# A change to a kernel

A Trainium2 kernel in raw Bass. Each change is traced through the code before it is run; then its result is given, and at the end why.

## The inputs

From the reference program:

~~~python
kernel_name = 'mk_flamingo_gated_d1_seqx_r4_1e1a6c'
~~~

The reference program's inputs, by name, type and shape:

~~~text
x: float32 [8, 256, 512]
ctx_2048: float32 [8, 256, 512]
g_xattn: float32 [1]
g_ffn: float32 [1]
L0_xattn_theta_w: float32 [128, 256]
L0_xattn_theta_b: float32 [128]
L0_xattn_phi_w: float32 [128, 256]
L0_xattn_phi_b: float32 [128]
L0_xattn_g_w: float32 [128, 256]
L0_xattn_g_b: float32 [128]
L0_xattn_ln_gamma: float32 [128, 512]
L0_xattn_ln_beta: float32 [128, 512]
L0_xattn_out_w: float32 [256, 128]
L0_xattn_out_b: float32 [256]
L0_ffn_w1: float32 [2048, 512]
L0_ffn_w2: float32 [2048, 512]
L0_ffn_w3: float32 [512, 2048]
~~~

## The kernel

This version passes the check below.

~~~python
from contextlib import ExitStack
import concourse.bass as bass
from concourse import mybir
F32 = mybir.dt.float32
BF16 = mybir.dt.bfloat16
F32R = mybir.dt.float32r
ALU = mybir.AluOpType
ACT = mybir.ActivationFunctionType
AX_X = mybir.AxisListType.X
P = 128
ROUND = 1.5 * 2.0 ** 23
LN_EPS = 1e-5
RMS_EPS = 1e-6
QUANT_EPS = 1e-5
QMAX = 127.0
class Tally:
    def __init__(self, sem):
        self.sem, self.n = sem, 0
    def inc(self, ins):
        ins.then_inc(self.sem, 1)
        self.n += 1
    def wait(self, eng):
        eng.wait_ge(self.sem, self.n)
def gated_cross_attention_bitffn(nc, x, ctx_in, gates_in, biases_in, theta_wt, phi_wt, g_wt, gamma, beta, out_wt, w1t, w2t, w3t,
                                 out):
    B, D, T = x.shape
    L = theta_wt.shape[1]
    FF = w1t.shape[1]
    DH = D // P
    TC = T // P
    NT = B * DH
    NU = NT // 2
    KI = T // P
    KF = FF // P
    FC = FF // 512
    WCOLS = KI * FF
    WCH = WCOLS // 4
    WP = WCOLS // 8
    HF = FF // 2
    assert L == P and D == 2 * P and T == 512 and B == 8 and FC == 4 and KF * T == WCOLS
    x_v = x.rearrange("b (h p) t -> b p h t", p=P)
    c_v = ctx_in.rearrange("b (h p) t -> b p h t", p=P)
    out_v = out.rearrange("b (h p) t -> p (b h) t", p=P)
    w_views = [w1t.rearrange("(k p) f -> p k f", p=P), w2t.rearrange("(k p) f -> p k f", p=P),
               w3t.rearrange("(k p) o -> p k o", p=P)]
    with ExitStack() as ctx:
        def sb(name, shape, dt=F32):
            return ctx.enter_context(nc.sbuf_tensor(name, shape, dt))
        def ps(name, shape, dt=F32):
            return ctx.enter_context(nc.psum_tensor(name, shape, dt))
        def sem(name):
            return ctx.enter_context(nc.semaphore(name))
        stage = sb("stage", [P, 2 * WCOLS])
        wq = sb("wq", [P, 3 * WCOLS], BF16)
        x2 = sb("x2", [P, NT * T])
        c_sb = sb("c_sb", [P, 2, DH, T])
        xn = sb("xn", [P, DH, T])
        th = sb("th", [P, 2, T], F32R)
        ph = sb("ph", [P, 2, T], F32R)
        gs = sb("gs", [P, 2, T])
        prob = sb("prob", [P, 2, TC, T])
        probT = sb("probT", [P, 2, T])
        hn = sb("hn", [P, T])
        theta_w = sb("theta_w", [P, DH, L])
        phi_w = sb("phi_w", [P, DH, L])
        g_w = sb("g_w", [P, DH, L])
        out_w = sb("out_w", [P, D])
        gam = sb("gam", [P, T])
        bet = sb("bet", [P, T])
        biases = sb("biases", [P, 3 + DH])
        gates = sb("gates", [P, 2])
        tg = sb("tg", [P, 2])
        ident = sb("ident", [P, P])
        identb = sb("identb", [P, P], BF16)
        avg = sb("avg", [P, P])
        neground = sb("neground", [P, 1])
        neghalf = sb("neghalf", [P, 2])
        xst = sb("xst", [P, DH, 6])
        xmv = sb("xmv", [P, DH, 2])
        xve = sb("xve", [P, DH])
        xrs = sb("xrs", [P, DH])
        nmax = sb("nmax", [P, TC])
        esum = sb("esum", [P, TC])
        rsum = sb("rsum", [P, TC])
        tst = sb("tst", [P, 6])
        tmv = sb("tmv", [P, 2])
        tsc = sb("tsc", [P, 8])
        wsum = sb("wsum", [P, 3, 8])
        wpart = sb("wpart", [P, 1])
        wmt = sb("wmt", [P, 1])
        winv = sb("winv", [P, 1])
        fk = sb("fk", [P, 3])
        y_even = sb("y_even", [P, 2, T])
        fst_u = sb("fst", [P, 2, 2, 6])
        fmv_u = sb("fmv", [P, 2, 2, 2])
        fsc_u = sb("fsc", [P, 2, 12, 2])
        s12 = sb("s12", [P, 2, 2, 2])
        m2 = sb("m2", [P, 2])
        ssq = sb("ssq", [P, 2])
        hsc = sb("hsc", [P, 8])
        dq = sb("dq", [P, 4])
        S1 = WCOLS
        y_sb = [y_even, stage[:, S1:S1 + WP].rearrange("p (k t) -> p k t", k=2)]
        xq = stage[:, S1 + WP:S1 + WP + T].bitcast(BF16)
        xT = [stage[:, S1 + WP + (1 + k) * T:S1 + WP + (2 + k) * T].bitcast(BF16) for k in range(2)]
        sil = [stage[:, S1 + WP + (3 + k) * T:S1 + WP + (4 + k) * T] for k in range(3)]
        h_sb = [stage[:, S1 + (4 + 2 * k) * WP:S1 + (6 + 2 * k) * WP] for k in range(2)]
        hq = [prob[:, k, 0:2].rearrange("p a t -> p (a t)").bitcast(BF16) for k in range(2)]
        hT = [prob[:, k, 2:4].rearrange("p a t -> p (a t)").bitcast(BF16) for k in range(2)]
        xo = [stage[:, 4 * WP + k * T:4 * WP + (k + 1) * T] for k in range(2)]
        junk = xn[:, :, :].rearrange("p h t -> p (h t)")
        banks = [ps(f"bank{n}", [P, 512]) for n in range(8)]
        b_th, b_ph, b_g, b_tx, b_at, b_st = banks[0], banks[1], banks[2], banks[3], banks[6], banks[7]
        b_pt = [banks[4], banks[5]]
        def b_sc(i, c):
            return banks[(4, 5, 6, 2)[c] if i == 0 else (0, 1, 0, 2)[c]]
        b_dn = [banks[3], banks[7]]
        pair0, pair1, pair2 = (banks[0], banks[1]), (banks[2], banks[6]), (banks[4], banks[5])
        def up_banks(n):
            if n < 8:
                return (pair0, pair0, pair2, pair0, pair2, pair1, pair0, pair2)[n]
            return (pair0, pair2, pair1)[(n - 8) % 3]
        (consts_loaded, theta_w_loaded, phi_w_loaded, g_w_loaded, small_loaded, ident_made, gates_ready, xvar_ready, xrstd_ready, xn_ready, cb_made,
         xc_made, proj_done, th_ready, ph_ready, g_ready, thl_ready, phl_ready, sc_done, smax_ready, exp_done, rsum_ready,
         pnorm_ready, pT_done, pT_ready, tx_done, lmean_ready, mu_done, dev_ready, var_done, txvar_ready, txrstd_ready,
         gam_done, hn_ready, z_ready, out_done, x2_ready, wabs_done, wpart_ready, wtot_done, winv_ready, wround_done,
         wq_done) = [sem(n) for n in (
            "consts_loaded", "theta_w_loaded", "phi_w_loaded", "g_w_loaded", "small_loaded", "ident_made", "gates_ready", "xvar_ready",
            "xrstd_ready", "xn_ready", "cb_made", "xc_made", "proj_done", "th_ready", "ph_ready", "g_ready", "thl_ready",
            "phl_ready", "sc_done", "smax_ready", "exp_done", "rsum_ready", "pnorm_ready", "pT_done", "pT_ready", "tx_done",
            "lmean_ready", "mu_done", "dev_ready", "var_done", "txvar_ready", "txrstd_ready", "gam_done", "hn_ready",
            "z_ready", "out_done", "x2_ready", "wabs_done", "wpart_ready", "wtot_done", "winv_ready", "wround_done",
            "wq_done")]
        x_loaded = [sem(f"x_loaded{b}") for b in range(B)]
        c_loaded = [sem(f"c_loaded{s}") for s in range(2)]
        w_loaded = [[sem(f"w_loaded{k}{c}") for c in range(4)] for k in range(2)]
        (fvar_ready, y_ready, fr_ready, fqs_ready, xq_ready, s12_ready, up1_done, up2_done,
         sil_done, hm_done, sq_done, hms_ready, hr_ready, qs_ready, hq_ready, dn_done, xo_ready, tail_a_ready, tail_q_ready,
         tail_t_done, tail_T_ready) = [sem(n) for n in (
            "fvar_ready", "y_ready", "fr_ready", "fqs_ready", "xq_ready", "s12_ready",
            "up1_done", "up2_done", "sil_done", "hm_done", "sq_done", "hms_ready", "hr_ready", "qs_ready", "hq_ready",
            "dn_done", "xo_ready", "tail_a_ready", "tail_q_ready", "tail_t_done", "tail_T_ready")]
        tail_q1_ready, tail_T1_ready = sem("tail_q1_ready"), sem("tail_T1_ready")
        xT_loaded = [sem(f"xT_loaded{k}") for k in range(2)]
        hT_loaded = [[sem(f"hT_loaded{k}{h}") for h in range(2)] for k in range(2)]
        xo_free = [sem(f"xo_free{k}") for k in range(2)]
        dve_chain, pool_chain = sem("dve_chain"), sem("pool_chain")
        NSMALL, NCONST = 2, 3
        block = ctx.enter_context(nc.Block())
        def piece(k, p):
            at = (k % 2) * WCOLS + p * WP
            return stage[:, at:at + WP]
        @block.sync
        def _(sp):
            def load_x(b):
                sp.dma_start(x2[:, 2 * b * T:2 * (b + 1) * T].rearrange("p (h t) -> p h t", h=DH), x_v[b])\
                    .then_inc(x_loaded[b], 16)
            def load_c(b):
                if b >= 2:
                    sp.wait_ge(xc_made, 2 * (b - 1))
                sp.dma_start(c_sb[:, b % 2], c_v[b]).then_inc(c_loaded[b % 2], 16)
            def load_weight(k, c):
                n = w_views[k].shape[1] // 4
                if k == 2:
                    sp.wait_ge(wq_done, 2 * c + 2)
                dst = stage[:, (k % 2) * WCOLS + c * WCH:(k % 2) * WCOLS + (c + 1) * WCH]
                sp.dma_start(dst.rearrange("p (k f) -> p k f", k=n), w_views[k][:, n * c:n * (c + 1), :])\
                    .then_inc(w_loaded[k % 2][c], 16)
            load_x(0)
            load_c(0)
            load_x(1)
            load_c(1)
            load_weight(0, 0)
            load_weight(0, 1)
            load_x(2)
            load_weight(0, 2)
            load_weight(0, 3)
            for dst, src in ((gam[:, :], gamma), (bet[:, :], beta), (out_w[:, :], out_wt)):
                sp.dma_start(dst, src).then_inc(consts_loaded, 16)
            load_weight(1, 0)
            load_weight(1, 1)
            load_c(2)
            load_weight(1, 2)
            load_weight(1, 3)
            load_x(3)
            load_c(3)
            load_x(4)
            load_x(5)
            load_c(4)
            load_x(6)
            load_x(7)
            load_weight(2, 0)
            load_c(5)
            load_weight(2, 1)
            load_weight(2, 2)
            load_c(6)
            load_weight(2, 3)
            load_c(7)
            def turn_x(u):
                sp.wait_ge(xq_ready, u + 1)
                if u >= 2:
                    sp.wait_ge(up2_done, 8 * (u - 1))
                sp.dma_start_transpose(xT[u % 2].rearrange("p (n r) -> p n r", r=P), xq).then_inc(xT_loaded[u % 2], 16)
            def turn_h(t):
                for half in range(2):
                    sp.wait_ge(hq_ready, 2 * t + half + 1)
                    if t >= 2 and half == 0:
                        sp.wait_ge(dn_done, t - 1)
                    lo, hi = half * HF, (half + 1) * HF
                    sp.dma_start_transpose(hT[t % 2][:, lo:hi].rearrange("p (n r) -> p n r", r=P), hq[t % 2][:, lo:hi])\
                        .then_inc(hT_loaded[t % 2][half], 16)
            def store(t):
                sp.wait_ge(xo_ready, t + 1)
                sp.dma_start(out_v[:, t:t + 1, :], xo[t % 2].rearrange("p (k t) -> p k t", k=1))\
                    .then_inc(xo_free[t % 2], 16)
            turn_x(0)
            turn_x(1)
            for t in range(1, NT):
                turn_h(t - 1)
                if t % 2 == 0 and t // 2 + 1 < NU:
                    turn_x(t // 2 + 1)
                if t >= 3:
                    store(t - 3)
            for t in range(NT - 3, NT):
                store(t)
            for k in range(2):
                sp.wait_ge(xo_free[k], 16 * NU)
        @block.gpsimd
        def _(pool):
            G = nc.gpsimd
            link = Tally(pool_chain)
            G.memset(ident[:, :], 0.0).then_inc(ident_made, 1)
            G.memset(identb[:, :], 0.0).then_inc(ident_made, 1)
            G.memset(avg[:, :], 1.0 / P).then_inc(ident_made, 1)
            G.memset(neghalf[:, :], -0.5).then_inc(ident_made, 1)
            G.memset(neground[:, :], -ROUND).then_inc(ident_made, 1)
            pool.wait_ge(ident_made, 5)
            for m in (ident, identb):
                G.affine_select(out=m[:, :], in_=m[:, :], compare_op=ALU.not_equal, fill=1.0, base=0,
                                pattern=[[-1, P]], channel_multiplier=1).then_inc(ident_made, 1)
            def power(dst, src):
                return G.tensor_tensor(dst, src, neghalf[:, 0:src.shape[1]], ALU.pow)
            def x_root(i):
                pool.wait_ge(xvar_ready, 2 * i + 2)
                if i >= 1:
                    pool.wait_ge(xn_ready, 2 * i)
                link.inc(G.tensor_scalar(xve[:, :], xmv[:, :, 1], LN_EPS, 1.0, ALU.add, ALU.mult))
                link.wait(pool)
                power(xrs[:, :], xve[:, :]).then_inc(xrstd_ready, 1)
            def tx_root(i):
                pool.wait_ge(txvar_ready, i + 1)
                power(tsc[:, 5:6], tsc[:, 4:5]).then_inc(txrstd_ready, 1)
            def normalise(i):
                pool.wait_ge(rsum_ready, i + 1)
                for c in range(TC):
                    G.tensor_scalar(prob[:, i % 2, c], prob[:, i % 2, c], rsum[:, c:c + 1], 1.0, ALU.mult, ALU.mult)\
                        .then_inc(pnorm_ready, 1)
            def gated_context(i):
                if i < 2:
                    pool.wait_ge(gates_ready, 1)
                pool.wait_ge(proj_done, 3 * i + 1)
                for o in range(DH):
                    at = c_sb[:, i % 2, o]
                    G.tensor_scalar(at, at, biases[:, 3 + o:4 + o], tg[:, 0:1], ALU.add, ALU.mult).then_inc(cb_made, 1)
            def weight_round(k, p):
                if p == 0:
                    pool.wait_ge(winv_ready, k + 1)
                G.tensor_scalar(piece(k, p), piece(k, p), winv[:, 0:1], ROUND, ALU.mult, ALU.add).then_inc(wround_done, 1)
            def rounds(k, lo, hi):
                for p in range(lo, hi):
                    weight_round(k, p)
            def prep_root(u):
                fmv, fsc = fmv_u[:, u % 2], fsc_u[:, u % 2]
                pool.wait_ge(fvar_ready, 2 * u + 2)
                link.inc(G.tensor_scalar(fsc[:, 0], fmv[:, :, 1], LN_EPS, 1.0, ALU.add, ALU.mult))
                link.wait(pool)
                link.inc(power(fsc[:, 1], fsc[:, 0]))
                link.wait(pool)
                link.inc(G.tensor_tensor(fsc[:, 4], fmv[:, :, 1], fsc[:, 1], ALU.mult))
                link.wait(pool)
                link.inc(G.tensor_tensor(fsc[:, 5], fsc[:, 4], fsc[:, 1], ALU.mult))
                link.wait(pool)
                link.inc(G.tensor_scalar(fsc[:, 2], fsc[:, 5], RMS_EPS, 1.0, ALU.add, ALU.mult))
                link.wait(pool)
                link.inc(power(fsc[:, 3], fsc[:, 2]))
                link.wait(pool)
                G.tensor_tensor(fsc[:, 7], fsc[:, 1], fsc[:, 3], ALU.mult).then_inc(fr_ready, 1)
            def prep_quant(u):
                y, fsc = y_sb[u % 2], fsc_u[:, u % 2]
                pool.wait_ge(fqs_ready, u + 1)
                for k in range(2):
                    link.inc(G.tensor_scalar(y[:, k], y[:, k], fsc[:, 11, k:k + 1], ROUND, ALU.mult, ALU.add))
                if u >= 1:
                    pool.wait_ge(xT_loaded[(u - 1) % 2], 16 * ((u - 1) // 2 + 1))
                link.wait(pool)
                G.tensor_scalar(xq, y[:, :, :].rearrange("p k t -> p (k t)"), -ROUND, 1.0, ALU.add, ALU.mult)\
                    .then_inc(xq_ready, 1)
            def root_h(t):
                pool.wait_ge(sq_done, 2 * t + 2)
                link.inc(G.tensor_tensor(hsc[:, 1:2], ssq[:, 0:1], ssq[:, 1:2], ALU.add))
                link.wait(pool)
                hms = G.tensor_scalar(hsc[:, 2:3], hsc[:, 1:2], 1.0 / FF, RMS_EPS, ALU.mult, ALU.add)
                hms.then_inc(hms_ready, 1)
                pool.wait_ge(hms_ready, t + 1)
                if t >= 1:
                    pool.wait_ge(qs_ready, t)
                power(hsc[:, 3:4], hsc[:, 2:3]).then_inc(hr_ready, 1)
            def quant_h(t):
                if t < 2:
                    pool.wait_ge(pT_done, 4 * (B - 1 + t))
                pool.wait_ge(qs_ready, t + 1)
                h = h_sb[t % 2]
                for half in range(2):
                    part = h[:, half * HF:(half + 1) * HF]
                    link.inc(G.tensor_scalar(part, part, hsc[:, 5:6], ROUND, ALU.mult, ALU.add))
                for half in range(2):
                    lo, hi = half * HF, (half + 1) * HF
                    if t >= 2:
                        pool.wait_ge(hT_loaded[t % 2][half], 16 * (t // 2))
                    pool.wait_ge(pool_chain, link.n - 1 + half)
                    G.tensor_scalar(hq[t % 2][:, lo:hi], h[:, lo:hi], -ROUND, 1.0, ALU.add, ALU.mult).then_inc(hq_ready, 1)
            x_root(0)
            gated_context(0)
            x_root(1)
            for i in range(1, B):
                normalise(i - 1)
                gated_context(i)
                if i + 1 < B:
                    x_root(i + 1)
                if i == 6:
                    prep_root(0)
                elif i == 7:
                    prep_quant(0)
                if 2 <= i <= 5:
                    rounds((i - 2) // 2, 4 * (i % 2), 4 * (i % 2) + 2)
                if i >= 2:
                    tx_root(i - 2)
                if 2 <= i <= 5:
                    rounds((i - 2) // 2, 4 * (i % 2) + 2, 4 * (i % 2) + 4)
                elif i == 7:
                    prep_root(1)
                    rounds(2, 0, 2)
            normalise(B - 1)
            tx_root(B - 2)
            rounds(2, 2, 4)
            prep_quant(1)
            rounds(2, 4, 8)
            tx_root(B - 1)
            root_h(0)
            quant_h(0)
            for t in range(2, NT):
                u = t // 2 + 1
                root_h(t - 1)
                if t == 2:
                    prep_root(2)
                quant_h(t - 1)
                if t % 2 == 0 and u < NU:
                    prep_quant(u)
                if t % 2 == 1 and u + 1 < NU:
                    prep_root(u + 1)
            root_h(NT - 1)
        @block.scalar
        def _(act):
            A = nc.scalar
            def load_projection(dst, src, loaded):
                act.dma_start(dst[:, :, :], src.rearrange("(h p) l -> p h l", p=P)).then_inc(loaded, 16)
            load_projection(theta_w, theta_wt, theta_w_loaded)
            act.dma_start(biases[:, :], biases_in).then_inc(small_loaded, 16)
            act.dma_start(gates[:, :], gates_in.rearrange("(a n) -> a n", a=1).to_broadcast([P, 2]))\
                .then_inc(small_loaded, 16)
            load_projection(phi_w, phi_wt, phi_w_loaded)
            load_projection(g_w, g_wt, g_w_loaded)
            act.wait_ge(small_loaded, 16 * NSMALL)
            A.activation(tg[:, :], gates[:, :], ACT.Tanh).then_inc(gates_ready, 1)
            def weight_abs(k, p):
                if p % 2 == 0:
                    act.wait_ge(w_loaded[k % 2][p // 2], 16 * (k // 2 + 1))
                at = k * WCOLS + p * WP
                A.activation(wq[:, at:at + WP], piece(k, p), ACT.Abs, accum_out=wsum[:, k, p:p + 1]).then_inc(wabs_done, 1)
            def weight_sign(k, p):
                act.wait_ge(wround_done, 8 * k + p + 1)
                at = k * WCOLS + p * WP
                A.activation(wq[:, at:at + WP], piece(k, p), ACT.Sign, bias=neground[:, 0:1]).then_inc(wq_done, 1)
            M, S = weight_abs, weight_sign
            weight_work = {
                0: (None,) * 7,
                1: (None, (M, 0, 2), (M, 0, 3), (M, 0, 4), (M, 0, 5), (M, 0, 6), (M, 0, 7)),
                2: ((M, 1, 0), (M, 1, 1), (M, 1, 2), (M, 1, 3), (M, 1, 4), (M, 1, 5), (M, 1, 6)),
                3: ((M, 1, 7), (S, 0, 0), (S, 0, 1), (S, 0, 2), (S, 0, 3), None, None),
                4: ((S, 0, 4), (S, 0, 5), (S, 0, 6), (S, 0, 7), (M, 2, 0), (M, 2, 1), (M, 2, 2)),
                5: ((S, 1, 0), (S, 1, 1), (S, 1, 2), (S, 1, 3), (M, 2, 3), (M, 2, 4), (M, 2, 5)),
                6: ((S, 1, 4), (S, 1, 5), (M, 2, 6), (M, 2, 7), None, (S, 1, 6), (S, 1, 7)),
                7: (None,) * 7,
            }
            def slot(i, n):
                if weight_work[i][n] is not None:
                    step, k, p = weight_work[i][n]
                    step(k, p)
            def theta_high(i):
                act.wait_ge(proj_done, 3 * i + 1)
                A.activation(th[:, 0], b_th[:, :], ACT.Identity, bias=biases[:, 0:1]).then_inc(th_ready, 1)
            def phi_high(i):
                act.wait_ge(proj_done, 3 * i + 2)
                A.activation(ph[:, 0], b_ph[:, :], ACT.Identity, bias=biases[:, 1:2]).then_inc(ph_ready, 1)
            def g_copy(i):
                act.wait_ge(proj_done, 3 * i + 3)
                A.copy(gs[:, i % 2], b_g[:, :]).then_inc(g_ready, 1)
            def relu(i):
                act.wait_ge(hn_ready, i + 1)
                A.activation(hn[:, :], hn[:, :], ACT.Relu).then_inc(z_ready, 1)
            def p_copy(i, c):
                act.wait_ge(pT_done, 4 * i + c + 1)
                A.copy(probT[:, c % 2], b_pt[c % 2][:, :]).then_inc(pT_ready, 1)
            def exp(i, c):
                act.wait_ge(smax_ready, 4 * i + c + 1)
                A.activation(prob[:, i % 2, c], b_sc(i, c)[:, :], ACT.Exp, bias=nmax[:, c:c + 1],
                             accum_out=esum[:, c:c + 1]).then_inc(exp_done, 1)
            def center(u):
                act.wait_ge(fvar_ready, 2 * u + 2)
                if u >= 2:
                    act.wait_ge(xq_ready, u - 1)
                for k in range(2):
                    A.activation(y_sb[u % 2][:, k], x2[:, (2 * u + k) * T:(2 * u + k + 1) * T], ACT.Identity, scale=-1.0,
                                 bias=fmv_u[:, u % 2, k, 0:1]).then_inc(y_ready, 1)
            def silu(t, c):
                n, u, k = 4 * t + c, t // 2, t % 2
                if c == 0 and k == 0:
                    act.wait_ge(s12_ready, 2 * u + 2)
                if n >= 3:
                    act.wait_ge(hm_done, n - 2)
                act.wait_ge(up1_done, n + 1)
                A.activation(sil[n % 3], up_banks(n)[0][:, :], ACT.Silu, scale=s12[:, u % 2, 0, k:k + 1]).then_inc(sil_done, 1)
            def square(t, half):
                act.wait_ge(hm_done, 4 * t + 2 * half + 2)
                if half == 0 and t >= 1:
                    act.wait_ge(hms_ready, t)
                A.activation(junk, h_sb[t % 2][:, half * HF:(half + 1) * HF], ACT.Square,
                             accum_out=ssq[:, half:half + 1]).then_inc(sq_done, 1)
            for i in range(B):
                slot(i, 0)
                theta_high(i)
                slot(i, 1)
                slot(i, 2)
                phi_high(i)
                slot(i, 3)
                slot(i, 4)
                if i == B - 2:
                    center(0)
                g_copy(i)
                if i >= 1:
                    p_copy(i - 1, 0)
                    p_copy(i - 1, 1)
                exp(i, 0)
                if i >= 1:
                    p_copy(i - 1, 2)
                exp(i, 1)
                slot(i, 5)
                if i >= 1:
                    p_copy(i - 1, 3)
                exp(i, 2)
                if i >= 2:
                    relu(i - 2)
                slot(i, 6)
                if i == B - 1:
                    center(1)
                exp(i, 3)
            silu(0, 0)
            weight_sign(2, 0)
            p_copy(B - 1, 0)
            p_copy(B - 1, 1)
            p_copy(B - 1, 2)
            p_copy(B - 1, 3)
            relu(B - 2)
            silu(0, 1)
            weight_sign(2, 1)
            silu(0, 2)
            square(0, 0)
            silu(0, 3)
            weight_sign(2, 2)
            silu(1, 0)
            square(0, 1)
            silu(1, 1)
            relu(B - 1)
            weight_sign(2, 3)
            silu(1, 2)
            square(1, 0)
            silu(1, 3)
            weight_sign(2, 4)
            weight_sign(2, 5)
            square(1, 1)
            weight_sign(2, 6)
            weight_sign(2, 7)
            center(2)
            for t in range(2, NT):
                u = t // 2 + 2
                silu(t, 0)
                silu(t, 1)
                square(t, 0)
                silu(t, 2)
                silu(t, 3)
                square(t, 1)
                if t % 2 == 1 and u < NU:
                    center(u)
            act.wait_ge(tail_a_ready, 1)
            for half in range(1):
                act.wait_ge(hT_loaded[1][half], 16 * (NU - 1))
            A.activation(hq[1][:, 0:HF], h_sb[1][:, 0:HF], ACT.Identity, bias=neground[:, 0:1]).then_inc(tail_q_ready, 1)
            act.wait_ge(tail_t_done, 1)
            A.copy(hT[1][:, 0:HF], banks[0][:, :].bitcast(BF16)).then_inc(tail_T_ready, 1)
        @block.vector
        def _(dve):
            V = nc.vector
            link = Tally(dve_chain)
            def x_tile(t):
                return x2[:, t * T:(t + 1) * T]
            def x_stats(b, o):
                if o == 0:
                    dve.wait_ge(x_loaded[b], 16)
                link.inc(V.bn_stats(xst[:, o], x_tile(2 * b + o)))
                if o == DH - 1:
                    link.wait(dve)
                    if b >= 1:
                        dve.wait_ge(xrstd_ready, b)
                    for k in range(DH):
                        V.bn_aggr(xmv[:, k], xst[:, k]).then_inc(xvar_ready, 1)
            def x_norm(b):
                dve.wait_ge(xvar_ready, 2 * b + 2)
                dve.wait_ge(xrstd_ready, b + 1)
                if b >= 1:
                    dve.wait_ge(proj_done, 3 * b)
                for o in range(DH):
                    V.tensor_scalar(xn[:, o], x_tile(2 * b + o), xmv[:, o, 0:1], xrs[:, o:o + 1], ALU.subtract, ALU.mult)\
                        .then_inc(xn_ready, 1)
            def residual(b):
                for o in range(DH):
                    dve.wait_ge(cb_made, 2 * b + o + 1)
                    V.tensor_tensor(x_tile(2 * b + o), c_sb[:, b % 2, o], x_tile(2 * b + o), ALU.add).then_inc(xc_made, 1)
            def low_part(i, dst, bank, column, high_ready, low_ready):
                dve.wait_ge(high_ready, i + 1)
                V.scalar_tensor_tensor(dst[:, 1], bank[:, :], biases[:, column:column + 1], dst[:, 0],
                                       ALU.add, ALU.subtract).then_inc(low_ready, 1)
            def row_max(i, c):
                dve.wait_ge(sc_done, 4 * i + c + 1)
                V.tensor_reduce(nmax[:, c:c + 1], b_sc(i, c)[:, :], AX_X, ALU.max, negate=True).then_inc(smax_ready, 1)
            def sum_inverse(i):
                dve.wait_ge(exp_done, 4 * i + 4)
                if i >= 1:
                    dve.wait_ge(pnorm_ready, 4 * i)
                V.reciprocal(rsum[:, :], esum[:, :]).then_inc(rsum_ready, 1)
            def tx_mean(i):
                dve.wait_ge(tx_done, i + 1)
                link.inc(V.bn_stats(tst[:, :], b_tx[:, :]))
                link.wait(dve)
                link.inc(V.bn_aggr(tmv[:, :], tst[:, :]))
                link.wait(dve)
                V.tensor_scalar(tsc[:, 0:1], tmv[:, 0:1], biases[:, 2:3], None, ALU.add).then_inc(lmean_ready, 1)
            def tx_dev(i):
                dve.wait_ge(mu_done, i + 1)
                dve.wait_ge(lmean_ready, i + 1)
                link.inc(V.tensor_scalar(tsc[:, 2:3], b_st[:, 0:1], tsc[:, 0:1], None, ALU.subtract))
                link.inc(V.tensor_scalar(tsc[:, 1:2], b_st[:, 0:1], -1.0, biases[:, 2:3], ALU.mult, ALU.add))
                dve.wait_ge(dve_chain, link.n - 1)
                V.tensor_scalar(tsc[:, 3:4], tsc[:, 2:3], tsc[:, 2:3], tmv[:, 1:2], ALU.mult, ALU.add).then_inc(dev_ready, 1)
            def tx_var(i):
                dve.wait_ge(var_done, i + 1)
                V.tensor_scalar(tsc[:, 4:5], b_st[:, 1:2], LN_EPS, None, ALU.add).then_inc(txvar_ready, 1)
            def tx_gamma(i):
                if i >= 1:
                    dve.wait_ge(out_done, 2 * i)
                link.wait(dve)
                V.scalar_tensor_tensor(hn[:, :], b_tx[:, :], tsc[:, 1:2], gam[:, :], ALU.add, ALU.mult).then_inc(gam_done, 1)
            def tx_norm(i):
                dve.wait_ge(txrstd_ready, i + 1)
                dve.wait_ge(gam_done, i + 1)
                V.scalar_tensor_tensor(hn[:, :], hn[:, :], tsc[:, 5:6], bet[:, :], ALU.mult, ALU.add).then_inc(hn_ready, 1)
            def add_out(i, o):
                dve.wait_ge(out_done, 2 * i + o + 1)
                dve.wait_ge(xc_made, 2 * i + o + 1)
                V.scalar_tensor_tensor(x_tile(2 * i + o), b_at[:, :], tg[:, 0:1], x_tile(2 * i + o), ALU.mult, ALU.add)\
                    .then_inc(x2_ready, 1)
            def weight_abs(p):
                dve.wait_ge(w_loaded[0][p // 2], 16)
                link.inc(V.tensor_reduce(wsum[:, 0, p:p + 1], piece(0, p), AX_X, ALU.add, apply_absolute_value=True))
            def weight_part(k):
                dve.wait_ge(wabs_done, 8 * k + 6)
                link.wait(dve)
                V.tensor_reduce(wpart[:, :], wsum[:, k], AX_X, ALU.add).then_inc(wpart_ready, 1)
            def weight_scale(k):
                dve.wait_ge(wtot_done, k + 1)
                link.inc(V.tensor_scalar(wmt[:, :], b_st[:, 4:5], 1.0 / WCOLS, QUANT_EPS, ALU.mult, ALU.max))
                link.wait(dve)
                if k >= 1:
                    dve.wait_ge(wround_done, 8 * k)
                V.reciprocal(winv[:, :], wmt[:, :]).then_inc(winv_ready, 1)
                link.inc(V.tensor_scalar(fk[:, k:k + 1], wmt[:, :], 1.0 / QMAX, tg[:, 1:2] if k == 2 else -1.0, ALU.mult, ALU.mult))
            def row_stats(u, k):
                dve.wait_ge(x2_ready, 2 * u + k + 1)
                link.inc(V.bn_stats(fst_u[:, u % 2, k], x_tile(2 * u + k)))
            def prep_mean(u):
                link.wait(dve)
                for k in range(2):
                    V.bn_aggr(fmv_u[:, u % 2, k], fst_u[:, u % 2, k]).then_inc(fvar_ready, 1)
            def prep_max(u, k):
                dve.wait_ge(y_ready, 2 * u + 1 + k)
                link.inc(V.tensor_reduce(fsc_u[:, u % 2, 6, k:k + 1], y_sb[u % 2][:, k], AX_X, ALU.max,
                                         apply_absolute_value=True))
            def prep_scale(u):
                fsc = fsc_u[:, u % 2]
                dve.wait_ge(fr_ready, u + 1)
                link.wait(dve)
                link.inc(V.tensor_tensor(fsc[:, 8], fsc[:, 6], fsc[:, 7], ALU.mult))
                link.wait(dve)
                link.inc(V.tensor_scalar(fsc[:, 9], fsc[:, 8], QUANT_EPS, None, ALU.max))
                link.wait(dve)
                link.inc(V.reciprocal(fsc[:, 10], fsc[:, 9]))
                V.tensor_scalar(s12[:, u % 2, 0], fsc[:, 9], fk[:, 0:1], None, ALU.mult).then_inc(s12_ready, 1)
                V.tensor_scalar(s12[:, u % 2, 1], fsc[:, 9], fk[:, 1:2], None, ALU.mult).then_inc(s12_ready, 1)
                link.wait(dve)
                V.scalar_tensor_tensor(fsc[:, 11], fsc[:, 10], QMAX, fsc[:, 7], ALU.mult, ALU.mult).then_inc(fqs_ready, 1)
            def hmul(t, c):
                n, u, k = 4 * t + c, t // 2, t % 2
                dve.wait_ge(up2_done, n + 1)
                dve.wait_ge(sil_done, n + 1)
                if c == 0 and k == 0:
                    dve.wait_ge(s12_ready, 2 * u + 2)
                if c == 0 and t >= 2:
                    dve.wait_ge(hq_ready, 2 * (t - 1))
                V.scalar_tensor_tensor(h_sb[k][:, c * 512:(c + 1) * 512], up_banks(n)[1][:, :], s12[:, u % 2, 1, k:k + 1],
                                       sil[n % 3], ALU.mult, ALU.mult).then_inc(hm_done, 1)
            def absmax(t, half):
                dve.wait_ge(hm_done, 4 * t + 2 * half + 2)
                link.inc(V.tensor_reduce(m2[:, half:half + 1], h_sb[t % 2][:, half * HF:(half + 1) * HF], AX_X, ALU.max,
                                         apply_absolute_value=True))
            def hidden_max(t):
                link.wait(dve)
                link.inc(V.tensor_scalar(hsc[:, 0:1], m2[:, 0:1], m2[:, 1:2], None, ALU.max))
            def hidden_scale(t):
                dve.wait_ge(hr_ready, t + 1)
                link.wait(dve)
                link.inc(V.tensor_scalar(hsc[:, 4:5], hsc[:, 0:1], hsc[:, 3:4], QUANT_EPS, ALU.mult, ALU.max))
                link.wait(dve)
                link.inc(V.reciprocal(hsc[:, 6:7], hsc[:, 4:5]))
                link.inc(V.tensor_scalar(dq[:, t % 4:t % 4 + 1], hsc[:, 4:5], fk[:, 2:3], None, ALU.mult))
                dve.wait_ge(dve_chain, link.n - 1)
                V.scalar_tensor_tensor(hsc[:, 5:6], hsc[:, 6:7], QMAX, hsc[:, 3:4], ALU.mult, ALU.mult).then_inc(qs_ready, 1)
            def down(t):
                dve.wait_ge(dn_done, t + 1)
                if t >= 2:
                    dve.wait_ge(xo_free[t % 2], 16 * (t // 2))
                V.scalar_tensor_tensor(xo[t % 2], b_dn[t % 2][:, :], dq[:, t % 4:t % 4 + 1], x_tile(t), ALU.mult, ALU.add)\
                    .then_inc(xo_ready, 1)
            for o in range(DH):
                x_stats(0, o)
            x_norm(0)
            for i in range(B):
                if i == 2:
                    dve.wait_ge(gates_ready, 1)
                    dve.wait_ge(consts_loaded, 16 * NCONST)
                if i in (2, 4, 7):
                    weight_part({2: 0, 4: 1, 7: 2}[i])
                if i >= 1:
                    sum_inverse(i - 1)
                if i >= 2:
                    tx_mean(i - 2)
                if i + 1 < B:
                    x_stats(i + 1, 0)
                else:
                    prep_max(0, 1)
                low_part(i, th, b_th, 0, th_ready, thl_ready)
                if i in (2, 4, 7):
                    weight_scale({2: 0, 4: 1, 7: 2}[i])
                if i >= 3:
                    add_out(i - 3, 0)
                if i + 1 < B:
                    x_stats(i + 1, 1)
                else:
                    prep_scale(0)
                if i >= 2:
                    tx_dev(i - 2)
                low_part(i, ph, b_ph, 1, ph_ready, phl_ready)
                if i >= 3:
                    add_out(i - 3, 1)
                if i >= 2:
                    tx_gamma(i - 2)
                if i == 4:
                    row_stats(0, 0)
                elif i == 5:
                    row_stats(0, 1)
                    prep_mean(0)
                elif i == 6:
                    row_stats(1, 0)
                elif i == 7:
                    row_stats(1, 1)
                    prep_mean(1)
                row_max(i, 0)
                if i >= 2:
                    tx_var(i - 2)
                residual(i)
                row_max(i, 1)
                if i == 6:
                    prep_max(0, 0)
                if i >= 2:
                    tx_norm(i - 2)
                row_max(i, 2)
                if i + 1 < B:
                    x_norm(i + 1)
                row_max(i, 3)
                if i == 0:
                    weight_abs(0)
                    weight_abs(1)
            sum_inverse(B - 1)
            tx_mean(B - 2)
            add_out(B - 3, 0)
            tx_dev(B - 2)
            add_out(B - 3, 1)
            tx_gamma(B - 2)
            hmul(0, 0)
            tx_var(B - 2)
            prep_max(1, 0)
            prep_max(1, 1)
            tx_norm(B - 2)
            prep_scale(1)
            hmul(0, 1)
            tx_mean(B - 1)
            hmul(0, 2)
            absmax(0, 0)
            add_out(B - 2, 0)
            hmul(0, 3)
            tx_dev(B - 1)
            add_out(B - 2, 1)
            tx_gamma(B - 1)
            hmul(1, 0)
            tx_var(B - 1)
            absmax(0, 1)
            hidden_max(0)
            hmul(1, 1)
            tx_norm(B - 1)
            hidden_scale(0)
            hmul(1, 2)
            absmax(1, 0)
            hmul(1, 3)
            add_out(B - 1, 0)
            absmax(1, 1)
            hidden_max(1)
            row_stats(2, 0)
            row_stats(2, 1)
            prep_mean(2)
            for t in range(2, NT):
                even, odd = t % 2 == 0 and t // 2 + 1 < NU, t % 2 == 1 and t // 2 + 2 < NU
                hmul(t, 0)
                if t == 2:
                    add_out(B - 1, 1)
                hidden_scale(t - 1)
                hmul(t, 1)
                if odd:
                    row_stats(t // 2 + 2, 0)
                    row_stats(t // 2 + 2, 1)
                absmax(t, 0)
                if odd:
                    prep_mean(t // 2 + 2)
                if even:
                    prep_max(t // 2 + 1, 0)
                    prep_max(t // 2 + 1, 1)
                hmul(t, 2)
                if t >= 3:
                    down(t - 3)
                if even:
                    prep_scale(t // 2 + 1)
                hmul(t, 3)
                absmax(t, 1)
                hidden_max(t)
            hidden_scale(NT - 1)
            dve.wait_ge(qs_ready, NT)
            h = h_sb[1]
            V.tensor_scalar(h[:, 0:HF], h[:, 0:HF], hsc[:, 5:6], ROUND, ALU.mult, ALU.add).then_inc(tail_a_ready, 1)
            link.inc(V.tensor_scalar(h[:, HF:], h[:, HF:], hsc[:, 5:6], ROUND, ALU.mult, ALU.add))
            dve.wait_ge(hT_loaded[1][1], 16 * (NU - 1))
            link.wait(dve)
            V.tensor_scalar(hq[1][:, HF:], h[:, HF:], -ROUND, 1.0, ALU.add, ALU.mult).then_inc(tail_q1_ready, 1)
            down(NT - 3)
            dve.wait_ge(tail_t_done, 2)
            V.tensor_copy(hT[1][:, HF:], banks[1][:, :].bitcast(BF16)).then_inc(tail_T1_ready, 1)
            down(NT - 2)
            down(NT - 1)
        @block.tensor
        def _(pe):
            mm, tr = nc.tensor.matmul, nc.tensor.transpose
            def theta(i):
                if i == 0:
                    pe.wait_ge(theta_w_loaded, 16)
                elif i == 1:
                    pe.wait_ge(thl_ready, 1)
                else:
                    pe.wait_ge(exp_done, 4 * i - 1)
                pe.wait_ge(c_loaded[i % 2], 16 * (i // 2 + 1))
                for h in range(DH):
                    last = mm(b_th[:, :], theta_w[:, h], c_sb[:, i % 2, h], start=h == 0, stop=h == DH - 1)
                last.then_inc(proj_done, 1)
            def phi(i):
                if i == 0:
                    pe.wait_ge(phi_w_loaded, 16)
                elif i == 1:
                    pe.wait_ge(phl_ready, 1)
                pe.wait_ge(xn_ready, 2 * i + 2)
                for h in range(DH):
                    last = mm(b_ph[:, :], phi_w[:, h], xn[:, h], start=h == 0, stop=h == DH - 1)
                last.then_inc(proj_done, 1)
            def g(i):
                if i == 0:
                    pe.wait_ge(g_w_loaded, 16)
                else:
                    pe.wait_ge(exp_done, 4 * i)
                for c in range(TC):
                    for h in range(DH):
                        last = mm(b_g[:, c * P:(c + 1) * P], xn[:, h, c * P:(c + 1) * P], g_w[:, h],
                                  start=h == 0, stop=h == DH - 1)
                last.then_inc(proj_done, 1)
            def scores(i, c):
                if c == 0:
                    pe.wait_ge(thl_ready, i + 1)
                    pe.wait_ge(phl_ready, i + 1)
                elif c == 2 and i >= 1:
                    pe.wait_ge(exp_done, 4 * i + 1)
                elif c == 3:
                    pe.wait_ge(g_ready, i + 1)
                for n, (a, b) in enumerate(((0, 0), (0, 1), (1, 0))):
                    last = mm(b_sc(i, c)[:, :], th[:, a, c * P:(c + 1) * P], ph[:, b], start=n == 0, stop=n == 2)
                last.then_inc(sc_done, 1)
            def turn_p(i, c):
                if i == 0 and c == 0:
                    pe.wait_ge(ident_made, 7)
                if c == 0:
                    pe.wait_ge(pnorm_ready, 4 * i + 4)
                if 4 * i + c >= 2:
                    pe.wait_ge(pT_ready, 4 * i + c - 1)
                for tc in range(TC):
                    last = tr(b_pt[c % 2][:, tc * P:(tc + 1) * P], prob[:, i % 2, tc, c * P:(c + 1) * P], ident[:, :])
                last.then_inc(pT_done, 1)
            def values(i, c):
                pe.wait_ge(pT_ready, 4 * i + c + 1)
                if c == 0 and i >= 1:
                    pe.wait_ge(gam_done, i)
                last = mm(b_tx[:, :], gs[:, i % 2, c * P:(c + 1) * P], probT[:, c % 2], start=c == 0, stop=c == TC - 1)
                if c == TC - 1:
                    last.then_inc(tx_done, 1)
            def out_proj(i, o):
                if i == 0 and o == 0:
                    pe.wait_ge(consts_loaded, 16 * NCONST)
                if i == B - 1 and o == 0:
                    pe.wait_ge(hm_done, 6)
                if 2 * i + o >= 1:
                    pe.wait_ge(x2_ready, 2 * i + o)
                if o == 0:
                    pe.wait_ge(z_ready, i + 1)
                mm(b_at[:, :], out_w[:, o * P:(o + 1) * P], hn[:, :], start=True, stop=True).then_inc(out_done, 1)
            def mean_mm(i, weight=None):
                pe.wait_ge(lmean_ready, i + 1)
                if i >= 1:
                    pe.wait_ge(txvar_ready, i)
                if weight is not None:
                    pe.wait_ge(winv_ready, weight + 1)
                mm(b_st[:, 0:1], avg[:, :], tsc[:, 0:1], start=True, stop=True).then_inc(mu_done, 1)
            def var_mm(i):
                pe.wait_ge(dev_ready, i + 1)
                mm(b_st[:, 1:2], avg[:, :], tsc[:, 3:4], start=True, stop=True).then_inc(var_done, 1)
            def weight_total(k, i):
                pe.wait_ge(wpart_ready, k + 1)
                if i >= 3:
                    pe.wait_ge(txvar_ready, i - 2)
                mm(b_st[:, 4:5], avg[:, :], wpart[:, :], start=True, stop=True).then_inc(wtot_done, 1)
            def up(t, c):
                n = 4 * t + c
                if n == 0:
                    pe.wait_ge(exp_done, 4 * B - 1)
                    pe.wait_ge(wq_done, 16)
                elif n == 2:
                    pe.wait_ge(pT_ready, 4 * B)
                elif n == 5:
                    pe.wait_ge(exp_done, 4 * B)
                    pe.wait_ge(x2_ready, 2 * (B - 1))
                elif n == 10:
                    pe.wait_ge(x2_ready, 2 * B)
                else:
                    pe.wait_ge(hm_done, {1: 1, 3: 2, 4: 3, 6: 4, 7: 5, 8: 7, 9: 8}.get(n, n - 2))
                if c == 0 and t % 2 == 0:
                    pe.wait_ge(xT_loaded[(t // 2) % 2], 16 * (t // 4 + 1))
                turned = xT[(t // 2) % 2]
                for w, (bank, done) in enumerate(zip(up_banks(n), (up1_done, up2_done))):
                    for q in range(KI):
                        at = w * WCOLS + q * FF + c * 512
                        row = ((t % 2) * KI + q) * P
                        last = mm(bank[:, :], turned[:, row:row + P], wq[:, at:at + 512], start=q == 0, stop=q == KI - 1)
                    last.then_inc(done, 1)
            def down(t):
                if t == 0:
                    pe.wait_ge(gam_done, B)
                    pe.wait_ge(wq_done, 24)
                elif t == 1:
                    pe.wait_ge(txvar_ready, B)
                else:
                    pe.wait_ge(xo_ready, t - 1)
                for q in range(KF):
                    if q % (KF // 2) == 0:
                        half = q // (KF // 2)
                        if t < NT - 1:
                            pe.wait_ge(hT_loaded[t % 2][half], 16 * (t // 2 + 1))
                        else:
                            pe.wait_ge((tail_T_ready, tail_T1_ready)[half], 1)
                    at = 2 * WCOLS + q * T
                    last = mm(b_dn[t % 2][:, :], hT[t % 2][:, q * P:(q + 1) * P], wq[:, at:at + T], start=q == 0, stop=q == KF - 1)
                last.then_inc(dn_done, 1)
            for i in range(B):
                theta(i)
                if i in (2, 4, 7):
                    weight_total({2: 0, 4: 1, 7: 2}[i], i)
                if i >= 3:
                    out_proj(i - 3, 0)
                phi(i)
                if i >= 2:
                    mean_mm(i - 2, {2: 0, 4: 1, 7: 2}.get(i))
                if i >= 3:
                    out_proj(i - 3, 1)
                g(i)
                if i >= 1:
                    turn_p(i - 1, 0)
                scores(i, 0)
                if i >= 2:
                    var_mm(i - 2)
                if i >= 1:
                    turn_p(i - 1, 1)
                    values(i - 1, 0)
                scores(i, 1)
                if i >= 1:
                    turn_p(i - 1, 2)
                    values(i - 1, 1)
                scores(i, 2)
                if i >= 1:
                    turn_p(i - 1, 3)
                    values(i - 1, 2)
                scores(i, 3)
                if i >= 1:
                    values(i - 1, 3)
            out_proj(B - 3, 0)
            up(0, 0)
            mean_mm(B - 2)
            out_proj(B - 3, 1)
            turn_p(B - 1, 0)
            turn_p(B - 1, 1)
            var_mm(B - 2)
            values(B - 1, 0)
            turn_p(B - 1, 2)
            values(B - 1, 1)
            turn_p(B - 1, 3)
            values(B - 1, 2)
            values(B - 1, 3)
            up(0, 1)
            up(0, 2)
            out_proj(B - 2, 0)
            up(0, 3)
            mean_mm(B - 1)
            out_proj(B - 2, 1)
            up(1, 0)
            var_mm(B - 1)
            up(1, 1)
            up(1, 2)
            up(1, 3)
            out_proj(B - 1, 0)
            for t in range(2, NT):
                for c in range(FC):
                    up(t, c)
                    if t == 2 and c == 0:
                        out_proj(B - 1, 1)
                down(t - 2)
            down(NT - 2)
            for half in range(2):
                pe.wait_ge((tail_q_ready, tail_q1_ready)[half], 1)
                for n in range(KF // 2):
                    at = (half * KF // 2 + n) * P
                    last = tr(banks[half][:, :].bitcast(BF16)[:, n * P:(n + 1) * P], hq[1][:, at:at + P], identb[:, :])
                last.then_inc(tail_t_done, 1)
            down(NT - 1)
def kernel(**inputs):
    import numpy as np
    import concourse.bacc as bacc
    from concourse.bass_utils import run_bass_kernel_spmd
    p = "L0_xattn_"
    arrays = {
        "x": inputs["x"], "ctx_in": inputs["ctx_2048"],
        "gates_in": np.concatenate([inputs["g_xattn"], inputs["g_ffn"]]),
        "biases_in": np.transpose(np.concatenate([inputs[p + n] for n in ("theta_b", "phi_b", "g_b", "out_b")])
                                  .reshape(-1, P)),
        "theta_wt": np.transpose(inputs[p + "theta_w"]), "phi_wt": np.transpose(inputs[p + "phi_w"]),
        "g_wt": np.transpose(inputs[p + "g_w"]),
        "gamma": inputs[p + "ln_gamma"], "beta": inputs[p + "ln_beta"],
        "out_wt": np.transpose(inputs[p + "out_w"]),
        "w1t": np.transpose(inputs["L0_ffn_w1"]), "w2t": np.transpose(inputs["L0_ffn_w2"]),
        "w3t": np.transpose(inputs["L0_ffn_w3"]),
    }
    arrays = {name: np.ascontiguousarray(a) for name, a in arrays.items()}
    nc = bacc.Bacc("TRN2", target_bir_lowering=False, num_devices=1)
    args = [nc.dram_tensor(f"{name}_dram", a.shape, mybir.dt.from_np(a.dtype), kind="ExternalInput").ap()
            for name, a in arrays.items()]
    out = nc.dram_tensor("out_dram", arrays["x"].shape, F32, kind="ExternalOutput").ap()
    gated_cross_attention_bitffn(nc, *args, out)
    r = run_bass_kernel_spmd(nc, [{f"{name}_dram": a for name, a in arrays.items()}], core_ids=[0])
    return r.results[0]["out_dram"]
~~~

## The check

Each version is built for the chip and then run in the instruction-level simulator with its race detector on. The run must end, and the outputs must be finite and agree with the reference within bounds. A version can fail by a data race, a semaphore race, a deadlock, NaN or inf, wrong values, a read of memory that it has not written, or a refusal by the build. The simulator fills memory that was never written with NaN and refuses most reads of bytes that still belong to an earlier tile.

## Change 1, to the kernel above

~~~diff
--- before.py
+++ after.py
@@ -490,11 +490,12 @@
             square(1, 1)
             weight_sign(2, 6)
             weight_sign(2, 7)
-            center(2)
             for t in range(2, NT):
                 u = t // 2 + 2
                 silu(t, 0)
                 silu(t, 1)
+                if t == 2:
+                    center(2)
                 square(t, 0)
                 silu(t, 2)
                 silu(t, 3)
@@ -741,16 +742,16 @@
             hmul(1, 3)
             add_out(B - 1, 0)
             absmax(1, 1)
+            add_out(B - 1, 1)
             hidden_max(1)
-            row_stats(2, 0)
-            row_stats(2, 1)
-            prep_mean(2)
             for t in range(2, NT):
                 even, odd = t % 2 == 0 and t // 2 + 1 < NU, t % 2 == 1 and t // 2 + 2 < NU
                 hmul(t, 0)
+                hidden_scale(t - 1)
                 if t == 2:
-                    add_out(B - 1, 1)
-                hidden_scale(t - 1)
+                    row_stats(2, 0)
+                    row_stats(2, 1)
+                    prep_mean(2)
                 hmul(t, 1)
                 if odd:
                     row_stats(t // 2 + 2, 0)
~~~

### Trace

1. Hunks.
 - ACT: `center(2)` moves from before the `for t in range(2, NT)` loop to between `silu(2, 1)` and `square(2, 0)`. It touches y_even, fmv slot 0, x2 tiles 4 and 5, `fvar_ready`, `xq_ready`, `y_ready`.
 - DVE, before the loop: `add_out(B - 1, 1)` now sits between `absmax(1, 1)` and `hidden_max(1)`. It touches banks[6], x2 tile 15, `out_done`, `x2_ready`. The row_stats/prep_mean group for u=2 leaves.
 - DVE, t=2: after `hmul(2, 0)` comes `hidden_scale(1)`, then `row_stats(2, 0)`, `row_stats(2, 1)`, `prep_mean(2)`, then `hmul(2, 1)`.

2. Can DVE block forever in the earlier add_out? It waits `out_done` >= 16 and `xc_made` >= 16. PE issues `out_proj(B-1, 0)`, `up(2, 0)`, `out_proj(B-1, 1)`. For n=8, up needs hm_done 7, and hmul(1,2) and hmul(1,3) both precede the add_out. It also needs `xT_loaded[1]` 16. That comes from `turn_x(1)`, second in the SP turn list, which needs xq_ready 2. Pool's `prep_quant(1)` precedes `tx_root(B - 1)`, whose result DVE has already consumed in `tx_norm(B-1)`. The second out_proj then needs x2_ready 15, supplied by add_out(B-1, 0). No link reaches `hmul(2, 0)`, so out_done reaches 16.

3. Does x2_ready 16 now mean too little? `elif n == 10: pe.wait_ge(x2_ready, 2 * B)` replaces the hm_done wait. It formerly followed hmul n=8 (hm_done 9); now it implies only hm_done 8. up n=10 writes `(10-8)%3=2`, pair1, banks 2 and 6. Their last FFN user is n=5, read by silu n=5 and hmul n=5; hm_done 6 covers both. The last reader of bank 6 is add_out(B-1,1) itself, whose completion gives 16. n=8 uses pair0, n=9 pair2. n=11 returns to pair0 and waits hm_done 9, which is n=8 read out. n=12 waits 10 for pair2, n=13 waits 11 for pair1. No bank collision; the missing hm_done 9 was not needed.

4. sil slots: silu(2,0), n=8, writes sil[2] after hm_done 6; silu(2,1), n=9, writes sil[0] after 7. These waits are explicit and never leaned on center(2). The s12 read has `s12_ready` >= 4.

5. Is there a cycle through hidden_scale(1) ahead of prep_mean(2)? hidden_scale(1) waits hr_ready 2. Pool's `root_h(1)` needs sq_done 4 and qs_ready 1, and stands before `prep_root(2)`, which waits fvar_ready 6. ACT's square(1,1) is before the loop. So Pool gives hr_ready 2, DVE gives qs_ready 2 then fvar_ready 6, Pool runs prep_root(2) and quant_h(1). hmul(2,0) needs hq_ready 2, from quant_h(0), issued before root_h(1), and sil_done 9, from silu(2,0), now ahead of center(2). Closed.

6. ACT: center(2) waits fvar_ready 6, behind hmul(2,0) and hidden_scale(1). Those need only silu(2,0) and square(1,1), already issued. silu(2,1) needs up1_done 10; up n=9 needs hm_done 8. DVE next wants sil_done 10 for hmul(2,1), then `prep_max(2, 0)` wants y_ready 5. center(2) is issued before square(2,0), so nothing circles. SP's turn_h(1) waits hq_ready 3 and 4, which quant_h(1) supplies.

7. Are center(2)'s buffers safe? y_even was read by prep_max(0) and prep_quant(0); `act.wait_ge(xq_ready, u - 1)` with u=2 waits for 1, which follows both via fqs_ready. y_even does not alias stage. fmv slot 0 is written by prep_mean(2) after DVE saw y_ready 2 and fr_ready 1, so the center(0) and prep_root(0) reads are finished. The next write to that slot is prep_mean(4) at t=5, after prep_max(2) and prep_scale(2) saw y_ready 6 and fr_ready 3.

8. prep_root(2) overwrites fsc slot 0, which prep_scale(0) read on DVE. fvar_ready 6 is still later in the DVE queue, strict FIFO in the Trainium skill. The VectorE page warns that the DRAIN does not make a same-engine read-after-write safe. Here row_stats increments the link and prep_mean does `link.wait(dve)`. hidden_max(1) does `link.wait(dve)` for m2, and hidden_scale(1) does so for hsc[0].

9. Tile 15: add_out waits xc_made 16 for residual's write, and row_stats(7, 1) waits x2_ready 16. hn is not rewritten after out_proj(B-1,1). hsc[5] is written after hr_ready 2 as in the former sequence. The row_stats(2, k) waits, 5 and 6, are long met. dve_chain targets are recomputed in issue order, and hidden_scale's `link.n - 1` pair stays adjacent.

10. Arithmetic and operands are unchanged. The riskiest new access is up(2,2) writing banks 2 and 6 with weaker implied progress; `pe.wait_ge(x2_ready, 2 * B)` closes it together with the earlier hm_done waits. The forecast is a pass.

Verdict before the run: it passes the check (chance of passing: 95 in 100).

### Result

The version passed the check. It also gave the right result on a Trainium2 chip.

## Why change 1 passed

A near version deadlocked:

~~~text
DeadlockException: Deadlock detected!
simulate(): machine quiescent with 28 timeline(s) still parked — deadlock:
  core 0 I-102: parked on SemWait { wait: SyncWait { sync_type: semaphore, id: 175, ant_name: Some("hq_ready"), wait_mode: sem_ge_imm, wait_value: Some(3), wait_reg: None }, receive_overhead_ns: 0 }
  core 0 I-1107: parked on SemWait { wait: SyncWait { sync_type: semaphore, id: 161, ant_name: Some("fvar_ready"), wait_mode: sem_ge_imm, wait_value: Some(6), wait_reg: None }, receive_overhead_ns: 4 }
[cut]
~~~

From that version to this one:

~~~diff
--- before.py
+++ after.py
@@ -491,9 +491,10 @@
             weight_sign(2, 6)
             weight_sign(2, 7)
-            center(2)
             for t in range(2, NT):
                 u = t // 2 + 2
                 silu(t, 0)
                 silu(t, 1)
+                if t == 2:
+                    center(2)
                 square(t, 0)
                 silu(t, 2)
~~~

The case turns on one wait cycle that the move of `prep_mean(2)` could have created. DVE now issues it after `hmul(2, 0)`, and that multiply waits `sil_done` 9, which `silu(2, 0)` supplies. On ACT, `center(2)` waits `fvar_ready` 6, which only `prep_mean(2)` brings. The line that keeps it right is `if t == 2:` with `center(2)` after `silu(t, 1)`: `silu(2, 0)` is issued first, DVE goes on, and `fvar_ready` reaches 6.

The near version has `center(2)` before the loop. ACT then stops at `fvar_ready` 6 with `silu(2, 0)` behind it, and DVE stops at `hmul(2, 0)` with `prep_mean(2)` behind it. The message shows a wait for `fvar_ready` 6. The excerpt names no engine, so I-1107 is likely either ACT's `center(2)` or Pool's `prep_root(2)`, which waits for the same value. I-102, `hq_ready` 3, is SP's `turn_h(1)`: it needs `quant_h(1)`, which stands behind `prep_root(2)` on Pool and needs `qs_ready` 2 from `hidden_scale(1)`, itself behind `hmul(2, 0)`.

In the kernel before the change `center(2)` also stood before the loop, but `prep_mean(2)` preceded `hmul(2, 0)`, so no cycle existed. The rule comes from the code: waits on an in-order queue hold everything behind them. The message confirms the stall.

The trace in hindsight. The forecast was right. Step 5 decided it: `hmul(2,0)` needs `sil_done` 9 "from silu(2,0), now ahead of center(2)", and step 6 finished the ACT side. Recounted: n=10 uses pair1, banks 2 and 6, last used by the FFN at n=5, and bank 6 after that by `out_proj(B - 1, 1)`, which `add_out(B - 1, 1)` reads; `x2_ready` 16 now follows only `hm_done` 8; `fvar_ready` 6, `hq_ready` 2, `y_ready` 5 and 6, and `xT_loaded[1]` 16 all match the code. The simulator pass settles for the checker the doubt about bank reuse at n=10 in step 3. The chip run gave the right result. No step rested on left-out lines.

To carry over. When a producer such as `prep_mean(2)` is moved behind a wait in its in-order queue, check that the engine supplying that wait does not first block on the moved producer; the consumer `center(2)` may have to move behind the supplying instruction too.
